# A change to a kernel

A Trainium2 kernel in raw Bass. Each change is traced through the code before it is run; then its result is given, and at the end why.

## The inputs

The reference program's inputs, by name, type and shape:

~~~text
x: float32 [4, 256, 256]
ctx_2048: float32 [4, 256, 256]
itok_BxS_13_99985: int32 [4, 256]
L0_attn_Wq: float32 [256, 256]
L0_attn_Wk: float32 [256, 256]
L0_attn_Wv: float32 [256, 256]
L0_attn_Wo: float32 [256, 256]
L0_xattn_gamma: float32 []
L0_ffn_w_up: float32 [512, 256]
L0_ffn_w_down: float32 [256, 512]
L1_attn_Wq: float32 [256, 32, 64]
L1_attn_bq: float32 [32, 64]
L1_attn_Wk: float32 [256, 8, 64]
L1_attn_bk: float32 [8, 64]
L1_attn_Wv: float32 [256, 8, 64]
L1_attn_bv: float32 [8, 64]
L1_attn_Wo: float32 [32, 64, 256]
L1_attn_bo: float32 [256]
L1_attn_sinks: float32 [32]
L1_ffn_gate_w: float32 [32, 256]
L1_ffn_Wg: float32 [32, 256, 96]
L1_ffn_Wu: float32 [32, 256, 96]
L1_ffn_Wd: float32 [32, 96, 256]
L1_ffn_cWg: float32 [16, 256, 128]
L1_ffn_cWu: float32 [16, 256, 128]
L1_ffn_cWd: float32 [16, 128, 256]
~~~

## The kernel

This version passes the check below. Parts that the changes do not touch are left out, as marked.

~~~python
import numpy as np
import concourse.bass as bass
from concourse import mybir
from contextlib import ExitStack
F32 = mybir.dt.float32
F32R = mybir.dt.float32r
BF16 = mybir.dt.bfloat16
U32 = mybir.dt.uint32
ALU = mybir.AluOpType
ACT = mybir.ActivationFunctionType
AX = mybir.AxisListType
B, S, D = 4, 256, 256
P = 128
NT = B * S // P
KD = D // P
H0, DK0 = 16, 16
HX, DX = 8, 32
I0 = 512
H1, HKV, D1 = 32, 8, 64
NQ1, NKV1 = H1 * D1, HKV * D1
NE, INTER = 32, 96
NC, CINTER = 16, 128
TOPK = 4
# ... lines 24 to 26 left out
NSORT = (NT * P + B * (P - 1)) // P
# ... lines 28 to 32 left out
MAGIC = 12582912.0
# ... lines 34 to 38 left out
class Chain:
    def __init__(self, eng, sem):
        self.eng, self.sem, self.n = eng, sem, 0
    def link(self, ins):
        self.n += 1
        ins.then_inc(self.sem, 1)
        self.eng.wait_ge(self.sem, self.n)
class Store:
    def __init__(self, nc, stack, passing=True):
        self.nc, self.stack, self.passing = nc, stack, passing
    def sb(self, name, shape, dt=F32):
        return self.stack.enter_context(self.nc.sbuf_tensor(name, shape, dt))
    def ps(self, name, shape, dt=F32):
        return self.stack.enter_context(self.nc.psum_tensor(name, shape, dt))
    spent = []
    def sem(self, name):
        sem = self.nc.alloc_semaphore(name)
        if self.passing:
            Store.spent.append(sem)
        return sem
# ... lines 59 to 64 left out
        self.groups, self.rows, self.q, self.k, self.v, self.out, self.merged = groups, rows, q, k, v, out, merged
def head_attention(nc, c, name, heads, *, mask=None, scale=1.0, sinks=None, new_sinks=()):
    slots = 2 * heads.groups
    R = heads.rows
    LT = 2
    with ExitStack() as stack:
        st = Store(nc, stack)
# ... lines 72 to 84 left out
        shifted = st.sem(name + "_shifted")
# ... lines 86 to 88 left out
        normed = st.sem(name + "_normed")
# ... lines 90 to 92 left out
        mixed = st.sem(name + "_mixed")
        stored = st.sem(name + "_stored")
# ... lines 95 to 151 left out
        def _(dve):
            def peak(t):
                dve.wait_ge(scored, t + 1)
                if mask is not None:
                    need(dve, expd, 4 * (t - 1))
                    for n in range(4):
                        first = sinks(t // 2, 2 * (t % 2) + n // 2, 1) if sinks is not None else 3.0e38
# ... lines 159 to 192 left out
        def _(act):
            def exps(t):
# ... lines 195 to 198 left out
                for n in range(4):
                    act.wait_ge(maxed, 4 * t + n + 1)
                    src = Sm[:, t % 2, n, 0:width] if mask is not None else psS[:, 2 * (t % 2) + n // 2, n % 2, :]
                    nc.scalar.activation(Pr[:, t % 4, n, :], src, ACT.Exp, bias=nm[:, t % 2, n:n + 1],
                                         scale=scale if mask is None else -1.0,
# ... lines 204 to 215 left out
        def _(pool):
            def sink(t):
                need(pool, expd, 4 * (t - 1))
                first = sinks(t // 2, 2 * (t % 2), 2)
                pool.tensor_copy(Sm[:, t % 2, :, S].rearrange("p (u t) -> p u t", u=2),
                                 first.unsqueeze(2).to_broadcast([P, 2, 2])).then_inc(sunk, 1)
            def norm(t):
                pool.wait_ge(recip, t + 1)
                p = Pr[:, t % 4, :, 0:S]
                pool.tensor_tensor(p, p, rd[:, t % 2, :].unsqueeze(2).to_broadcast([P, 4, S]),
                                   ALU.mult).then_inc(normed, 1)
# ... lines 227 to 233 left out
class Norm:
    def __init__(self, nc, consts, st, name, R=None):
        self.nc = nc
        self.R = st.sb(name + "_R", [P, NT, D]) if R is None else R
        self.stats = st.sb(name + "_stats", [P, NT, 6])
        self.mv = st.sb(name + "_mv", [P, NT, 2])
        self.std = st.sb(name + "_std", [P, NT])
        self.rstd = st.sb(name + "_rstd", [P, NT])
# ... lines 242 to 245 left out
        self.normed = st.sem(name + "_normed")
    def begin(self, dve):
        self.chain = Chain(dve, self.chain_sem)
    def stat(self, t, last=None):
        self.chain.link(self.nc.vector.bn_stats(self.stats[:, t, :], self.R[:, t, :]))
        done = self.nc.vector.bn_aggr(self.mv[:, t, :], self.stats[:, t, :])
        if t == NT - 1 if last is None else last:
            done.then_inc(self.has_var, 1)
# ... lines 254 to 260 left out
    def root(self, act):
        act.wait_ge(self.has_var, 1)
        self.nc.scalar.activation(self.std[:, :], self.mv[:, :, 1], ACT.Sqrt,
                                  bias=self.eps[:, 0:1]).then_inc(self.has_std, 1)
    def apply(self, dve, out):
        dve.wait_ge(self.has_std, 1)
        self.chain.link(self.nc.vector.reciprocal(self.rstd[:, :], self.std[:, :]))
        for t in range(NT):
            self.nc.vector.tensor_scalar(out[:, t, :], self.R[:, t, :], self.mv[:, t, 0:1],
                                         self.rstd[:, t:t + 1], ALU.subtract,
                                         ALU.mult).then_inc(self.normed, 1)
def staggered(stages, count=NT):
    for time in range(count + len(stages) - 1):
        for s in reversed(range(len(stages))):
            if 0 <= time - s < count and stages[s] is not None:
                stages[s](time - s)
class Ternary:
    def __init__(self, st):
        self.TU = st.sb("TU", [P, KD, I0], BF16)
        self.TD = st.sb("TD", [P, I0 // P, D], BF16)
        self.scale = st.sb("w_scale", [P, 2])
def project_0(nc, c, XT, W0, QT, KT, V, WU, WD, identb, ternary, loads, load_w0, load_rest):
    QK = 4 * P
    with ExitStack() as stack:
        st = Store(nc, stack)
        ps = st.ps("p0_ps", [P, 2, 512])
        psV = st.ps("p0_psV", [P, 2, 512])
# ... lines 288 to 291 left out
        wtmp = st.sb("p0_wtmp", [P, 2, 1024])
        wabs = st.sb("p0_wabs", [P, 2])
        winv = st.sb("p0_winv", [P, 2])
# ... lines 295 to 300 left out
        v_made = st.sem("p0_v_made")
        v_kept = st.sem("p0_v_kept")
        w_abs = st.sem("p0_w_abs")
        w_mean = st.sem("p0_w_mean")
        order = st.sem("p0_dve")
# ... lines 306 to 310 left out
        def _(pe):
            def turn(t):
                pe.wait_ge(roped, 2 * t + 2)
                need(pe, kept, t - 1)
                for a in range(2):
                    rows = padded[:, t % 2, a].rearrange("p h d -> p (h d)")
                    for g in range(4):
                        last = nc.tensor.transpose(psT[:, t % 2, a, g * P:(g + 1) * P],
                                                   rows[:, g * P:(g + 1) * P], c["ident"])
                last.then_inc(turned, 1)
            pe.wait_ge(loads["w0"], 16)
            for t in range(NT):
                pe.wait_ge(loads["xT%d" % (t // 4)], 16)
                need(pe, rot, 3 * (t - 1))
                for k in range(KD):
                    last = nc.tensor.matmul(ps[:, t % 2, :], XT[:, k, t * P:(t + 1) * P], W0[:, k, 0:QK],
# ... lines 327 to 332 stand in the diff
                last.then_inc(v_made, 1)
# ... lines 334 to 345 stand in the diff
                dve.wait_ge(made, t + 1)
                need(dve, roped, 2 * (t - 1))
                nc.vector.tensor_tensor(T1[:, t % 2, :].rearrange("p (r j) -> p r j", j=8),
                                        ps[:, t % 2, :].rearrange("p (r j) -> p r j", j=8),
                                        c["cos0"][:, t % 2, :].unsqueeze(1).to_broadcast([P, 64, 8]),
                                        ALU.mult).then_inc(rot, 1)
                out = T2[:, t % 2, :].rearrange("p (a e h j) -> p e a h j", a=2, e=2, h=H0)
                src = ps[:, t % 2, :].rearrange("p (a e h j) -> p e a h j", a=2, e=2, h=H0)
                for e in range(2):
                    nc.vector.tensor_tensor(
                        out[:, e], src[:, 1 - e],
                        c["sin0"][:, t % 2, e, :].unsqueeze(1).unsqueeze(1).to_broadcast([P, 2, H0, 8]),
                        ALU.mult).then_inc(rot, 1)
                if t == 3:
                    dve.wait_ge(loads["wff"], 32)
# ... lines 361 to 380 stand in the diff
            pool.memset(V[:], 0.0).then_inc(cleared, 1)
            pool.wait_ge(cleared, 1)
# ... lines 383 to 393 left out
        def _(act):
# ... lines 395 to 403 left out
            for t in range(NT):
                act.wait_ge(v_made, t + 1)
                out = V.rearrange("p (b g) k (h d) -> p b g k h d", g=4, h=4)[:, t // 2, :, t % 2, :, 0:DK0]
                nc.scalar.activation(out, psV[:, t % 2, 0:D].rearrange("p (g h d) -> p g h d", g=4, h=4),
                                     ACT.Copy).then_inc(v_kept, 1)
# ... lines 409 to 411 left out
class Layer0Plan:
    LAG = 2
    def __init__(self):
        order = (("self", 0), ("self", 1), ("self", 2), ("self", 3), ("cross", 0), ("cross", 1), ("cross", 2),
# ... lines 416 to 434 left out
def layer_0(nc, c, X, QT, KT, V, AT, WO0, CTX, CT, GM, loads):
# ... lines 436 to 438 left out
    with ExitStack() as stack:
        st = Store(nc, stack)
        R = st.sb("l0_R", [P, NT, D])
# ... lines 442 to 449 left out
        mv = st.sb("l0_mv", [P, 2, NT, 2])
        var = st.sb("l0_var", [P, 2, NT])
        rstd = st.sb("l0_rstd", [P, 2, NT])
# ... lines 453 to 462 left out
        def _(pe):
            def score(t):
# ... lines 465 to 470 left out
                for qt in range(2):
                    for u in range(2):
                        n = 2 * (t % 2) + u
                        rows = slice(n * 32, (n + 1) * 32)
# ... lines 475 to 482 left out
            def turn(t):
                pe.wait_ge(s["normed"], t + 1)
# ... lines 485 to 491 left out
                            last = nc.tensor.transpose(psT[:, u, at:at + P], p, c["ident"])
                        else:
                            last = nc.tensor.matmul(psT[:, u, at:at + P], p, c["ident"], start=True, stop=True)
                    last.then_inc(s["turned"], 1)
            def mix(t):
# ... lines 497 to 504 left out
                for n in range(4):
                    rows = slice(n * 32, (n + 1) * 32)
# ... lines 507 to 541 left out
        def _(dve):
# ... lines 543 to 575 left out
                    nc.vector.tensor_copy(AT[:, 4 * b + g, :], psO[:, unit % 2, 0:S]).then_inc(s["stored"], 1)
# ... lines 577 to 586 left out
            def take(i):
# ... lines 588 to 591 left out
                nc.vector.tensor_tensor(R[:, 2 * b:2 * b + 2, :], psO[:, unit % 2, :].rearrange("p (t d) -> p t d", t=2),
                                        X[:, 2 * b:2 * b + 2, :], ALU.add).then_inc(s["stored"], 1)
                dve.wait_ge(s["stored"], unit + 1)
# ... lines 595 to 603 left out
            def apply(which, b):
                dve.wait_ge(s["has_rstd"], roots.index((which, b)) + 1)
                for t in (2 * b, 2 * b + 1):
                    nc.vector.tensor_scalar(X[:, t, :], R[:, t, :], mv[:, which, t, 0:1], rstd[:, which, t:t + 1],
                                            ALU.subtract, ALU.mult).then_inc(s["cross_x" if which else "self_x"], 1)
# ... lines 609 to 631 left out
        def _(act):
            def exps(t):
                need(act, s["turned"], 2 * (t - 3))
                need(act, s["recip"], t - 1)
                for n in range(4):
                    act.wait_ge(s["maxed"], 4 * t + n + 1)
                    n_keys = plan.keys(t, n % 2)
                    nc.scalar.activation(Pr[:, t % 4, n, 0:n_keys], Sm[:, t % 2, n, 0:n_keys], ACT.Exp,
                                         bias=nm[:, t % 2, n:n + 1], scale=-1.0, accum_out=den[:, t % 2, n:n + 1]).then_inc(s["expd"], 1)
            def keep(t):
                act.wait_ge(s["turned"], 2 * t + 1)
                i = t // 2
                if i >= 2:
                    act.wait_ge(s["mixed"], plan.unit[i - 2] + 1)
# ... lines 646 to 653 left out
        def _(pool):
            link = Chain(pool, s["rooted"]).link
            def norm(t):
# ... lines 657 to 664 left out
                last.then_inc(s["normed"], 1)
            def root(n):
                which, b = roots[n]
                pool.wait_ge(s["has_var"], n + 1)
                tiles = slice(2 * b, 2 * b + 2)
# ... lines 670 to 685 left out
        self.index = st.sb("or_index", [P, NSORT, 2], U32)
        self.owner = st.sb("or_owner", [1, NOWN], mybir.dt.int32)
def output_1(nc, c, X, QT, WO1, BO1, TOK, order, unsorted, stored, W_in, w_in, loads):
    with ExitStack() as stack:
        st = Store(nc, stack)
        E = B
# ... lines 692 to 695 left out
        ln = Norm(nc, c, st, "o1")
# ... lines 697 to 702 left out
        first = st.sb("or_first", [P, E])
# ... lines 704 to 710 left out
        in_place = st.sb("or_in_place", [P, NT, P], F32R)
        number = st.sb("or_number", [P, NSORT])
        empty = st.sb("or_empty", [P, NSORT])
# ... lines 714 to 726 stand in the diff
                pe.wait_ge(s["own"], 1)
                mine = own.rearrange("p t e -> p (t e)")
                nc.tensor.matmul(psR[:, 0:NT * E], c["before"], mine, start=True, stop=True)
                nc.tensor.matmul(psR[:, NT * E:2 * NT * E], c["ones"], mine, start=True,
                                 stop=True).then_inc(s["ranked"], 1)
            def invert():
                pe.wait_ge(s["owned"], 1)
                nc.tensor.matmul(psN[0:1, 0:NOWN], owner[:, 0:1], c["ident"][0:NOWN, 0:NOWN],
# ... lines 735 to 754 left out
        def _(pool):
            pool.wait_ge(s["located"], 1)
            pool.tensor_tensor(in_tile[:, :, :], in_tile[:, :, :].bitcast(F32),
                               c["pairs"][:, 0:NT].unsqueeze(2).to_broadcast([P, NT, NSORT + 1]),
                               ALU.mult).then_inc(s["numbered"], 1)
        @block.vector
        def _(dve):
# ... lines 762 to 766 left out
            def own_experts():
# ... lines 768 to 775 left out
                nc.vector.tensor_tensor(own[:, :, :], ge[:, :, 0:E], ge[:, :, 1:E + 1],
                                        ALU.subtract).then_inc(s["own"], 1)
# ... lines 778 to 807 left out
                link(nc.vector.tensor_scalar(over[:, :], end[0:NOWN, :], c["pairs"][0:NOWN, 0:1], None, ALU.is_lt))
# ... lines 809 to 831 left out
            for t in range(NT):
                dve.wait_ge(s["made"], t + 1)
                nc.vector.tensor_tensor(ln.R[:, t, :], ps[:, t % 4, 0:D], X[:, t, :],
                                        ALU.add).then_inc(s["taken"], 1)
                dve.wait_ge(s["taken"], t + 1)
                ln.stat(t)
# ... lines 838 to 840 left out
                    indices()
            ln.apply(dve, X)
# ... lines 843 to 848 stand in the diff
        TU, TD, wsc = ternary.TU, ternary.TD, ternary.scale
        xt = st.sb("ff_xt", [P, KD, P])
# ... lines 851 to 853 left out
        hr = st.sb("ff_hr", [P, I0])
        h = st.sb("ff_h", [P, I0])
# ... lines 856 to 875 left out
        ln = Norm(nc, c, st, "ff")
# ... lines 877 to 879 left out
        ident, identb = c["ident"], c["identb"]
# ... lines 881 to 948 left out
        def _(act):
# ... lines 950 to 954 left out
            def round1(t):
                act.wait_ge(s["q1"], t + 1)
                need(act, s["q1T"], t)
                nc.scalar.activation(q1b[:, :], q1[:, :], ACT.Copy, bias=-MAGIC).then_inc(s["q1b"], 1)
# ... lines 959 to 963 left out
            def relu(t):
                act.wait_ge(s["up"], t + 1)
                nc.scalar.activation(hr[:, :], psU[:, :], ACT.Relu,
                                     scale=dq[:, 0, t:t + 1]).then_inc(s["hr"], 1)
# ... lines 968 to 1053 left out
def project_1(nc, c, X, W1, BQK, BV, QT, KT, V, loads):
    PAIRS1 = HKV // 4 + HKV
    with ExitStack() as stack:
        st = Store(nc, stack)
        XT = st.sb("p1_XT", [P, KD, NT * P])
        T = st.sb("p1_T", [P, 2, 4, 512])
        E = st.sb("p1_E", [P, 3, 2, 512])
        ps = st.ps("p1_ps", [P, 3, 2, 512])
        psX = st.ps("p1_psX", [P, KD, 2 * P])
        psV = st.ps("p1_psV", [P, 512])
# ... lines 1064 to 1071 left out
        v_kept = st.sem("p1_v_kept")
# ... lines 1073 to 1088 left out
        def move(queue, e, moved):
            for i, (n, g) in enumerate(jobs):
                queue.wait_ge(roped, 2 * i + 1 + e)
# ... lines 1092 to 1142 left out
        def _(dve):
            def value(t):
                dve.wait_ge(v_made, t + 1)
                out = V.rearrange("p (v b) k d -> p v b k d", b=B)[:, :, t // 2, t % 2, :]
                nc.vector.tensor_tensor(out, psV.rearrange("p (v d) -> p v d", v=HKV),
                                        BV.rearrange("p (v d) -> p v d", v=HKV), ALU.add).then_inc(v_kept, 1)
# ... lines 1149 to 1165 left out
        def _(pool):
            for i in range(len(jobs)):
                pool.wait_ge(turned, i + 1)
                need(pool, moved_e[i % 3], landed(i - 3))
                pool.tensor_tensor(E[:, i % 3, 0, :], T[:, i % 2, 0, :], T[:, i % 2, 2, :],
                                   ALU.subtract).then_inc(roped, 1)
# ... lines 1172 to 1178 stand in the diff
        xg = st.sb("te_xg", [P, NSORT, D])
        xt = st.sb("te_xt", [P, 2, KD, P])
        sg = st.sb("te_sg", [P, 2, D])
# ... lines 1182 to 1185 left out
        R = st.sb("te_R", [P, NT, D + 2])
        std = st.sb("te_std", [P, NT])
        rstd = st.sb("te_rstd", [P, NT])
# ... lines 1189 to 1194 left out
        psL = st.ps("te_psL", [P, 512])
        gathered = [st.sem("te_gathered%d" % k) for k in range(NSORT)]
        back = [st.sem("te_back%d" % g) for g in range(G)]
# ... lines 1198 to 1214 stand in the diff
                    in_offset=bass.IndirectOffsetOnAxis(ap=order.index[:, k, 0:1], axis=0),
                    bounds_check=NT * P - 1, oob_is_err=True).then_inc(gathered[k], 16)
            for k in range(NSORT):
                pool.wait_ge(s["mixed"], k + 1)
                pool.indirect_dma_start(
                    out=mixed, out_offset=bass.IndirectOffsetOnAxis(ap=order.index[:, k, 1:2], axis=0),
# ... lines 1221 to 1223 left out
        def _(pe):
# ... lines 1225 to 1236 left out
            def x_turn(k):
                pe.wait_ge(gathered[k], 16)
# ... lines 1239 to 1259 left out
            def z_turn(g):
                pe.wait_ge(s["normed"], 2 * g + 2)
                need(pe, s["zt"], g - 1)
                for t in range(2):
                    for kk in range(KD):
                        last = nc.tensor.transpose(psX[:, g % 2, (2 * t + kk) * P:(2 * t + kk + 1) * P],
                                                   X[:, 2 * g + t, kk * P:(kk + 1) * P], c["ident"][:, :])
                last.then_inc(s["zT"], 1)
            def logit(g):
                pe.wait_ge(s["zt"], g + 1)
                if g == 0:
                    pe.wait_ge(loads["gate"], 16)
                for t in range(2):
                    for kk in range(KD):
# ... lines 1274 to 1280 stand in the diff
                act.wait_ge(s["xT"], k + 1)
                need(act, s["h"], k - 1)
                nc.scalar.activation(xt[:, k % 2], psX[:, k % 2, 0:D].rearrange("p (k t) -> p k t", k=KD),
# ... lines 1284 to 1294 left out
            def root(g):
                act.wait_ge(back[g], 16)
                nc.scalar.activation(std[:, 2 * g:2 * g + 2], R[:, 2 * g:2 * g + 2, D + 1], ACT.Sqrt,
                                     bias=c["eps"][:, 0:1]).then_inc(s["std"], 1)
# ... lines 1299 to 1305 left out
            for g in range(G):
                act.dma_start(R[:, 2 * g:2 * g + 2, :],
                              mixed[g * 2 * P:(g + 1) * 2 * P].rearrange("(t p) d -> p t d", p=P)
                              ).then_inc(back[g], 16)
# ... lines 1310 to 1318 left out
            act.wait_ge(s["logits"], G)
# ... lines 1320 to 1324 left out
        def _(dve):
            def gated(k):
                dve.wait_ge(s["sg"], k + 1)
                need(dve, s["aT"], k - 1)
                nc.vector.tensor_tensor(a[:, k % 2, :], psH[:, k % 2, 0:D], sg[:, k % 2, :],
                                        ALU.mult).then_inc(s["a"], 1)
            def take(k):
# ... lines 1332 to 1335 left out
                nc.vector.bn_stats(stats[:, k, :], y[:, k, 0:D]).then_inc(s["stat"], 1)
                dve.wait_ge(s["stat"], k + 1)
                nc.vector.bn_aggr(y[:, k, D:D + 2], stats[:, k, :]).then_inc(s["mixed"], 1)
            staggered([None, gated, None, take], NSORT)
            for g in range(G):
                pair = slice(2 * g, 2 * g + 2)
                dve.wait_ge(back[g], 16)
                dve.wait_ge(s["std"], g + 1)
                nc.vector.reciprocal(rstd[:, pair], std[:, pair]).then_inc(s["rstd"], 1)
                dve.wait_ge(s["rstd"], g + 1)
                for t in range(2 * g, 2 * g + 2):
                    nc.vector.tensor_scalar(X[:, t, :], R[:, t, 0:D], R[:, t, D:D + 1], rstd[:, t:t + 1],
                                            ALU.subtract, ALU.mult).then_inc(s["normed"], 1)
def route(nc, c, tiles):
    with ExitStack() as stack:
        st = Store(nc, stack)
# ... lines 1352 to 1354 left out
        top = st.sb("ro_top", [P, NT, 8])
# ... lines 1356 to 1360 left out
        before = st.sb("ro_before", [P, P], BF16)
        ones = st.sb("ro_ones", [P, P], BF16)
        full = st.sb("ro_full", [P, NE])
        ends = st.sb("ro_ends", [P, 2, NE + NE // 2])
        first = st.sb("ro_first", [P, NE])
# ... lines 1366 to 1409 left out
        def _(act):
            nc.scalar.activation(before[:, :], c["before"], ACT.Copy)
            nc.scalar.activation(ones[:, :], c["ones"], ACT.Copy).then_inc(s["bf16"], 1)
            act.wait_ge(s["shift"], 1)
# ... lines 1414 to 1416 left out
        def _(pool):
            for k in range(TOPK):
                which = slice(k * NT, (k + 1) * NT)
                pool.wait_ge(s["located"], k + 1)
                pool.tensor_tensor(in_tile[:, which, :], in_tile[:, which, :].bitcast(F32),
                                   c["pairs"][:, which].unsqueeze(2).to_broadcast([P, NT, NTILE]),
                                   ALU.mult).then_inc(s["numbered"], 1)
        @block.vector
        def _(dve):
# ... lines 1426 to 1442 left out
            nc.vector.tensor_reduce(nmx[:, :], lg[:, :, :], AX.X, ALU.max, negate=True).then_inc(s["shift"], 1)
# ... lines 1444 to 1462 left out
            link(nc.vector.tensor_scalar(over[:, :], end[0:NHALF, :], c["pairs"][0:NHALF, 0:1], None, ALU.is_lt))
# ... lines 1464 to 1488 left out
QSIZE, KSIZE, VSIZE = HKV * 2 * B * S, HKV * B * S, 32 * 2 * D1
class Weights:
    def __init__(self, room, spare):
        c_size = NC * KD * 2 * CINTER
        assert c_size + NE * D == QSIZE and NE * KD * 2 * INTER == KSIZE + VSIZE
        self.c_in = room[:, 0:c_size].rearrange("p (a n) -> p a n", n=2 * CINTER)
        self.w_out = room[:, c_size:QSIZE].rearrange("p (a n) -> p a n", n=D)
        self.w_in = room[:, QSIZE:].rearrange("p (a n) -> p a n", n=2 * INTER)
        self.c_out = spare.rearrange("p (a n) -> p a n", n=D)
        self.room = room
    def sums(self):
# ... lines 1500 to 1510 stand in the diff
        self.chunk = st.sb("ti_chunk", [1, NHALF], mybir.dt.int32)
        self.index = st.sb("ti_index", [P, NTILE, 2], U32)
        self.weight = st.sb("ti_weight", [P, TOPK, NT])
        self.total = st.sb("ti_total", [P, NT])
    def take(self, spare):
# ... lines 1516 to 1522 stand in the diff
        xt = st.sb("ex_xt", [P, 2, KD, P])
        sg = st.sb("ex_sg", [P, 2, INTER + CINTER])
# ... lines 1525 to 1527 left out
        picked = st.sb("ex_picked", [P, TOPK, NT, NE])
        w_in = st.sb("ex_w_in", [P, 2, KD, 2 * INTER])
        c_in = st.sb("ex_c_in", [P, 2, KD, 2 * CINTER])
        w_out = st.sb("ex_w_out", [P, 2, D])
# ... lines 1532 to 1538 stand in the diff
        psD = st.ps("ex_psD", [P, 2, 512])
        summed = (psX[:, 0, 0:D], psX[:, 1, 0:D], psG[:, 0, 0:D])
        gathered = [st.sem("ex_gathered%d" % i) for i in range(4)]
        scattered = [st.sem("ex_scattered%d" % i) for i in range(4)]
        s = {n: st.sem("ex_" + n) for n in (
# ... lines 1544 to 1550 stand in the diff
        block = stack.enter_context(nc.Block())
        def owner_of(owners, engine, table, count, half):
            at = half - half % 8
# ... lines 1554 to 1559 left out
            return k - lag if 0 <= k - lag < NTILE else None
        @block.gpsimd
        def _(pool):
# ... lines 1563 to 1568 stand in the diff
                    pool.indirect_dma_start(
                        out=xg[:, k % 4, :], out_offset=None, in_=rows,
                        in_offset=bass.IndirectOffsetOnAxis(ap=tiles.index[:, k, 0:1], axis=0),
                        bounds_check=NT * P - 1, oob_is_err=True).then_inc(gathered[k % 4], 16)
                j = lagging(k, LAG)
                if j is not None:
                    pool.wait_ge(s["ycopied"], j + 1)
                    pool.indirect_dma_start(
# ... lines 1577 to 1602 stand in the diff
            for k in range(NTILE + 3):
                if k < NTILE:
                    held[k] = (owner_of(owners, mybir.EngineType.PE, tiles.owner, NE, 2 * k),
                               owner_of(owners, mybir.EngineType.PE, tiles.chunk, NC, 2 * k))
                    pe.wait_ge(gathered[k % 4], 16 * (k // 4) + 16)
                    need(pe, s["xcopied"], k - 1)
                    for kk in range(KD):
                        last = nc.tensor.transpose(psX[:, k % 2, kk * P:(kk + 1) * P],
                                                   xg[:, k % 4, kk * P:(kk + 1) * P], c["ident"][:, :])
# ... lines 1612 to 1666 left out
            pe.wait_ge(s["spread"], 1)
            for n, t in enumerate(BY_MATRIX):
                pe.wait_ge(came[t], 16)
                nc.tensor.matmul(summed[n], c["ident"], X[:, t, :], start=True, stop=False)
# ... lines 1671 to 1673 left out
                last.then_inc(s["added"], 1)
        @block.scalar
        def _(act):
# ... lines 1677 to 1679 left out
            for k in range(NTILE + 3):
                if k < NTILE:
                    held[k] = owner_of(owners, mybir.EngineType.Activation, tiles.owner, NE, 2 * k + 1)
                    need(act, s["hidden"], k - 1)
                    nc.scalar.activation(w_in[:, k % 2],
                                         W.w_in[:, bass.ds(held[k] * KD, KD), :], ACT.Copy).then_inc(s["w_in"], 1)
# ... lines 1686 to 1696 left out
                if j is not None:
                    need(act, s["downed"], j - 1)
                    nc.scalar.activation(w_out[0:INTER, j % 2, :],
                                         W.w_out[0:INTER, bass.ds(held.pop(j), 1), :].rearrange("p a n -> p (a n)"),
                                         ACT.Copy).then_inc(s["w_out"], 1)
                j = lagging(k, 3)
                if j is not None:
# ... lines 1704 to 1717 stand in the diff
            owners, held = {}, {}
            dve.wait_ge(loads["c_in"], 16)
            dve.wait_ge(loads["c_out"], 16)
            for k in range(NTILE + 3):
                if k < NTILE:
                    held[k] = owner_of(owners, mybir.EngineType.DVE, tiles.chunk, NC, 2 * k + 1)
                    need(dve, s["hidden"], k - 1)
                    nc.vector.tensor_copy(c_in[:, k % 2],
                                          W.c_in[:, bass.ds(held[k] * KD, KD), :]).then_inc(s["c_in"], 1)
                j = lagging(k, 1)
                if j is not None:
# ... lines 1729 to 1732 left out
                    nc.vector.scalar_tensor_tensor(out=a[:, j % 2, 1, :],
                                                   in0=psG[:, j % 2, 2 * INTER + CINTER:2 * (INTER + CINTER)],
                                                   scalar=SMALL_SCALE, in1=sg[:, j % 2, INTER:],
                                                   op0=ALU.mult, op1=ALU.mult).then_inc(s["acted"], 1)
# ... lines 1737 to 1746 left out
            ln.begin(dve)
            link = ln.chain.link
            link(nc.vector.tensor_tensor(picked[:, :, :, :], tiles.sel[:, :, :, :],
                                         tiles.ex[:, :, :].unsqueeze(1).to_broadcast([P, TOPK, NT, NE]), ALU.mult))
# ... lines 1751 to 1794 stand in the diff
             causal=S, window=2 * S, cos1=S, sin1=S, nothing=S, eps=1, power=1, large=1)
def decoder(nc, x, xT, ctx, ctxT, tok, w0, wo0, gamma, wu, wd, had, w1, bqk, bv, wo1, bo1, sinks, gate,
            w_in, w_out, c_in, c_out, table, out):
    stack = ExitStack()
    with stack:
        Store.spent.clear()
        top = Store(nc, stack, passing=False)
        X = top.sb("X", [P, NT, D])
        TB = top.sb("table", [P, sum(TABLE.values())])
        identb = top.sb("identb", [P, P], BF16)
        CT = top.sb("CT", [P, B, KD, D])
        TOK = top.sb("TOK", [P, NT], mybir.dt.int32)
        GM = top.sb("GM", [P, 1])
        order = Order(top)
        tiles = Tiles(top)
        loads = {n: top.sem("load_" + n) for n in (
# ... lines 1811 to 1816 stand in the diff
        pairs = nc.dram_tensor("pairs", (TOPK * NT * P, D), F32, kind="Internal").ap()
        c, at = {}, 0
# ... lines 1819 to 1832 left out
        with ExitStack() as layer0:
# ... lines 1834 to 1839 left out
            ternary = Ternary(l0)
            with ExitStack() as attn0:
# ... lines 1842 to 1846 left out
                with ExitStack() as proj0:
# ... lines 1848 to 1852 left out
                    def load_rest(sp):
# ... lines 1854 to 1863 left out
                        sp.dma_start(CT[:], ctxT.rearrange("b (k p) s -> p (b k) s", p=P)).then_inc(loads["ctxT"], 16)
                        sp.dma_start(HAD[:], had.rearrange("(k p) o -> p k o", p=P)).then_inc(loads["had"], 16)
                        sp.dma_start(TOK[:], tok).then_inc(loads["tok"], 16)
                        sp.dma_start(GM[:], gamma.to_broadcast([P, 1])).then_inc(loads["gamma"], 16)
                        sp.dma_start(SK[:], sinks.to_broadcast([P, H1])).then_inc(loads["sinks"], 16)
                        sp.dma_start(BO1[:], bo1.to_broadcast([P, D])).then_inc(loads["bo1"], 16)
# ... lines 1870 to 1874 left out
        room = ea.sb("room", [P, QSIZE + KSIZE + VSIZE])
        spare = W1.rearrange("p k n -> p (k n)")
        W = Weights(room, spare[:, 0:NC * D])
        with ExitStack() as layer1:
# ... lines 1879 to 1883 left out
            with ExitStack() as proj1:
                BQK = Store(nc, proj1).sb("BQK", [P, 20])
                BV = Store(nc, proj1).sb("BV", [P, NKV1])
                with nc.Block() as block:
                    @block.sync
                    def _(sp):
                        sp.dma_start(BQK[:], bqk).then_inc(loads["bias1"], 16)
                        sp.dma_start(BV[:], bv.to_broadcast([P, NKV1])).then_inc(loads["bias1"], 16)
# ... lines 1892 to 1900 left out
            def sinks_of(g, n, count):
                first = (g // B) * 4 + n
# ... lines 1903 to 1910 left out
            output_1(nc, c, X, QT1, WO1, BO1, TOK, order, unsorted, stored, W.w_in, w_in, loads)
        tiles.take(spare[:, NC * D:])
# ... lines 1913 to 1930 stand in the diff
    part = np.arange(P)
    inv0 = f(1.0) / f(10000.0) ** (np.arange(0, DK0, 2, dtype=f) / f(DK0))
# ... lines 1933 to 1940 left out
    values = dict(
        ident=np.eye(P), ones=np.ones((P, P)),
        slots=np.tile(np.arange(P), (P, 1)), before=part[:, None] < part,
        pairs=np.arange(TOPK * NT) * P + part[:, None] + 1,
# ... lines 1945 to 1954 left out
def arrays_of(inputs):
# ... lines 1956 to 1960 left out
    flat = lambda a: a.reshape(D, -1)
# ... lines 1962 to 1993 left out
~~~

## The check

Each version is built for the chip and then run in the instruction-level simulator with its race detector on. The run must end, and the outputs must be finite and agree with the reference within bounds. A version can fail by a data race, a semaphore race, a deadlock, NaN or inf, wrong values, a read of memory that it has not written, or a refusal by the build. The simulator fills memory that was never written with NaN and refuses most reads of bytes that still belong to an earlier tile.

## Change 1, to the kernel above

~~~diff
--- before.py
+++ after.py
@@ -327,6 +327,12 @@
                                             start=(k == 0), stop=(k == KD - 1))
                 last.then_inc(made, 1)
                 need(pe, v_kept, t - 1)
+                if t == 5:
+                    pe.wait_ge(w_abs, 1)
+                    nc.tensor.matmul(psV[:, 1, D:D + 2], c["ones"], wabs[:, :], start=True,
+                                     stop=True).then_inc(w_mean, 1)
+                if t == 7:
+                    pe.wait_ge(order, 1)
                 for k in range(KD):
                     last = nc.tensor.matmul(psV[:, t % 2, 0:D], XT[:, k, t * P:(t + 1) * P], W0[:, k, QK:QK + D],
                                             start=(k == 0), stop=(k == KD - 1))
@@ -334,12 +340,26 @@
                 if t > 0:
                     turn(t - 1)
             turn(NT - 1)
-            pe.wait_ge(w_abs, 1)
-            pe.wait_ge(v_kept, NT)
-            nc.tensor.matmul(psV[:, 0, 0:2], c["ones"], wabs[:, :], start=True, stop=True).then_inc(w_mean, 1)
         @block.vector
         def _(dve):
             flat = [WU.rearrange("p k n -> p (k n)"), WD.rearrange("p k n -> p (k n)")]
+            link = Chain(dve, order).link
+            def scale_weights():
+                dve.wait_ge(w_mean, 1)
+                link(nc.vector.tensor_scalar(ternary.scale[:, :], psV[:, 1, D:D + 2], 1.0 / (D * I0), 1e-5,
+                                             ALU.mult, ALU.max))
+                link(nc.vector.reciprocal(winv[:, :], ternary.scale[:, :]))
+                for j in range(2):
+                    last = nc.vector.tensor_scalar(wtmp[:, j, :], flat[j], winv[:, j:j + 1], 1.0, ALU.mult, ALU.min)
+                link(last)
+            def clip_weights():
+                for j in range(2):
+                    last = nc.vector.tensor_scalar(wtmp[:, j, :], wtmp[:, j, :], -1.0, MAGIC, ALU.max, ALU.add)
+                link(last)
+            def round_weights():
+                for j in range(2):
+                    out = (ternary.TU, ternary.TD)[j][:, :, :].rearrange("p k n -> p (k n)")
+                    nc.vector.tensor_scalar(out, wtmp[:, j, :], MAGIC, None, ALU.subtract)
             dve.wait_ge(loads["consts"], 16)
             nc.vector.tensor_copy(identb[:], c["ident"])
             for t in range(NT):
@@ -361,20 +381,8 @@
                     for j, w in enumerate(flat):
                         last = nc.vector.tensor_reduce(wabs[:, j:j + 1], w, AX.X, ALU.add, apply_absolute_value=True)
                     last.then_inc(w_abs, 1)
-            link = Chain(dve, order).link
-            dve.wait_ge(w_mean, 1)
-            link(nc.vector.tensor_scalar(ternary.scale[:, :], psV[:, 0, 0:2], 1.0 / (D * I0), 1e-5,
-                                         ALU.mult, ALU.max))
-            link(nc.vector.reciprocal(winv[:, :], ternary.scale[:, :]))
-            for j in range(2):
-                last = nc.vector.tensor_scalar(wtmp[:, j, :], flat[j], winv[:, j:j + 1], 1.0, ALU.mult, ALU.min)
-            link(last)
-            for j in range(2):
-                last = nc.vector.tensor_scalar(wtmp[:, j, :], wtmp[:, j, :], -1.0, MAGIC, ALU.max, ALU.add)
-            link(last)
-            for j in range(2):
-                out = (ternary.TU, ternary.TD)[j][:, :, :].rearrange("p k n -> p (k n)")
-                nc.vector.tensor_scalar(out, wtmp[:, j, :], MAGIC, None, ALU.subtract)
+                if t >= 5:
+                    (scale_weights, clip_weights, round_weights)[t - 5]()
         @block.gpsimd
         def _(pool):
             pool.memset(padded[:], 0.0)
@@ -714,13 +722,14 @@
         s = {n: st.sem("o1_" + n) for n in ("made", "taken", "own", "ranked", "owned", "located", "placed",
                                            "numbered", "rowed", "ordered")}
         block = stack.enter_context(nc.Block())
+        def keep_rows(queue, t):
+            queue.wait_ge(ln.normed, t + 1)
+            queue.dma_start(unsorted[t * P:(t + 1) * P], X[:, t, :]).then_inc(stored, 16)
         @block.sync
         def _(sp):
             sp.dma_start(W_in, w_in).then_inc(loads["w_in"], 16)
-            for g in range(NT // 2):
-                sp.wait_ge(ln.normed, 2 * g + 2)
-                sp.dma_start(unsorted[g * 2 * P:(g + 1) * 2 * P].rearrange("(t p) d -> p t d", p=P),
-                             X[:, 2 * g:2 * g + 2, :]).then_inc(stored, 16)
+            for t in range(0, NT, 2):
+                keep_rows(sp, t)
         @block.tensor
         def _(pe):
             def rank():
@@ -843,6 +852,8 @@
         @block.scalar
         def _(act):
             ln.root(act)
+            for t in range(1, NT, 2):
+                keep_rows(act, t)
 def feed_forward_0(nc, c, X, HAD, ternary, loads):
     with ExitStack() as stack:
         st = Store(nc, stack)
@@ -1172,7 +1183,7 @@
                 need(pool, moved_o[i % 3], landed(i - 3))
                 pool.tensor_tensor(E[:, i % 3, 1, :], T[:, i % 2, 3, :], T[:, i % 2, 1, :],
                                    ALU.add).then_inc(roped, 1)
-def token_experts(nc, c, X, CT, GW, tiles, order, load_weights, loads, unsorted, stored, mixed, rows):
+def token_experts(nc, c, X, CT, GW, tiles, order, load_weights, loads, unsorted, stored, mixed, rows, in_rows):
     with ExitStack() as stack:
         st = Store(nc, stack)
         G = NT // 2
@@ -1198,17 +1209,16 @@
         scattered = st.sem("te_scattered")
         s = {n: st.sem("te_" + n) for n in ("xT", "xt", "h", "sg", "a", "aT", "at", "down", "taken", "stat", "mixed",
                                            "std", "rstd", "normed", "zT", "zt", "logits")}
-        in_rows = st.sem("te_in_rows")
         block = stack.enter_context(nc.Block())
         @block.sync
         def _(sp):
-            load_weights(sp, gathered, back)
-            sp.wait_ge(s["normed"], NT)
-            sp.dma_start(rows.rearrange("(t p) d -> p t d", p=P), X[:]).then_inc(in_rows, 16)
-            sp.wait_ge(in_rows, 16)
+            def hand_over(sp):
+                sp.wait_ge(s["normed"], NT)
+                sp.dma_start(rows.rearrange("(t p) d -> p t d", p=P), X[:]).then_inc(in_rows, 16)
+            load_weights(sp, gathered, hand_over)
         @block.gpsimd
         def _(pool):
-            pool.wait_ge(stored, 16 * G)
+            pool.wait_ge(stored, 16 * NT)
             for k in range(NSORT):
                 pool.indirect_dma_start(
                     out=xg[:, k, :], out_offset=None, in_=unsorted,
@@ -1274,7 +1284,7 @@
                         last = nc.tensor.matmul(psL[:, (2 * g + t) * NE:(2 * g + t + 1) * NE], zT[:, g % 2, t, kk, :],
                                                 GW[:, kk, :], start=(kk == 0), stop=(kk == KD - 1))
                 last.then_inc(s["logits"], 1)
-            staggered([z_turn, logit], G)
+            staggered([z_turn, None, logit], G)
         @block.scalar
         def _(act):
             def keep_xt(k):
@@ -1500,11 +1510,14 @@
         n = NT * TOPK * D
         return (self.room[:, 0:n].rearrange("p (t k d) -> p t k d", t=NT, k=TOPK),
                 self.room[:, n:n + NT * D].rearrange("p (t d) -> p t d", t=NT))
+    def diagonals(self):
+        n = len(BY_MATRIX) * TOPK * P
+        return self.room[:, NT * (TOPK + 2) * D:NT * (TOPK + 2) * D + n].rearrange("p (n k q) -> p n k q", k=TOPK, q=P)
     def residual(self):
         first = NT * (TOPK + 1) * D
         return self.room[:, first:first + NT * D].rearrange("p (t d) -> p t d", t=NT)
 LAG = 6
-BY_POOL, BY_VECTOR, BY_MATRIX = (1, 3), ((0, 2), (4,)), (5, 6, 7)
+BY_VECTOR, BY_MATRIX = (0, 1, 4, 5, 7), (2, 3, 6)
 class Tiles:
     def __init__(self, st):
         self.owner = st.sb("ti_owner", [1, NHALF], mybir.dt.int32)
@@ -1516,7 +1529,7 @@
         n = NT * NE
         self.lg, self.sc, self.ex = (spare[:, i * n:(i + 1) * n].rearrange("p (t e) -> p t e", t=NT) for i in range(3))
         self.sel = spare[:, 3 * n:(3 + TOPK) * n].rearrange("p (k t e) -> p k t e", k=TOPK, t=NT)
-def experts(nc, c, X, tiles, W, rows, pairs, out, loads):
+def experts(nc, c, X, tiles, W, rows, in_rows, pairs, out, loads):
     with ExitStack() as stack:
         st = Store(nc, stack)
         xg = st.sb("ex_xg", [P, 4, D])
@@ -1532,7 +1545,8 @@
         c_out = st.sb("ex_c_out", [P, 2, D])
         G, Z = W.sums()
         ln = Norm(nc, c, st, "co", R=W.residual())
-        diag = st.sb("co_diag", [P, len(BY_MATRIX), TOPK, P])
+        shift = st.sb("co_shift", [P, NT])
+        diag = W.diagonals()
         psX = st.ps("ex_psX", [P, 2, 512])
         psG = st.ps("ex_psG", [P, 2, 512])
         psA = st.ps("ex_psA", [P, 2, 512])
@@ -1544,7 +1558,7 @@
             "padded",
             "w_in", "c_in", "w_out", "c_out",
             "xturned", "xcopied", "hidden", "gated", "acted", "aturned", "acopied", "downed", "ycopied",
-            "spread", "scaled", "order", "summed", "added")}
+            "weighted", "spread", "scaled", "added", "shifted", "applied")}
         came = [st.sem("co_came%d" % t) for t in range(NT)]
         written = st.sem("co_written")
         view = pairs.rearrange("(k t p) d -> t p k d", k=TOPK, p=P)
@@ -1563,6 +1577,7 @@
             for n in range(2):
                 last = pool.memset(a[:, n, 0, :], 0.0)
             last.then_inc(s["padded"], 1)
+            pool.wait_ge(in_rows, 16)
             for k in range(NTILE + LAG):
                 if k < NTILE:
                     need(pool, s["xturned"], k - 3)
@@ -1577,26 +1592,18 @@
                         out=pairs, out_offset=bass.IndirectOffsetOnAxis(ap=tiles.index[:, j, 1:2], axis=0),
                         in_=y[:, j % 4, :], in_offset=None, bounds_check=TOPK * NT * P - 1,
                         oob_is_err=False).then_inc(scattered[j % 4], 16)
-            link = Chain(pool, s["order"]).link
-            for n, t in enumerate(BY_POOL):
-                pool.wait_ge(s["scaled"], n + 1)
-                for k in range(TOPK):
-                    last = pool.tensor_tensor(ln.R[:, t, :], X[:, t, :] if k == 0 else ln.R[:, t, :],
-                                              G[:, t, k, :], ALU.add)
-                    if k < TOPK - 1:
-                        link(last)
-                last.then_inc(s["summed"], 1)
         @block.sync
         def _(sp):
             for v in range(4):
                 sp.wait_ge(scattered[v], 16 * (NTILE // 4))
             for t in range(NT):
                 sp.dma_start(G[:, t], view[t]).then_inc(came[t], 16)
-            for n in range(2):
-                sp.wait_ge(ln.normed, 4 * n + 4)
-                sp.dma_start(out[4 * n:4 * n + 4].rearrange("t p d -> p t d"),
-                             Z[:, 4 * n:4 * n + 4, :]).then_inc(written, 16)
-            sp.wait_ge(written, 32)
+            for first in range(0, NT, 2):
+                sp.wait_ge(ln.normed, sum(1 for t in BY_VECTOR if t < first + 2))
+                sp.wait_ge(s["applied"], max(1, sum(1 for t in BY_MATRIX if t < first + 2)))
+                sp.dma_start(out[first:first + 2].rearrange("t p d -> p t d"),
+                             Z[:, first:first + 2, :]).then_inc(written, 16)
+            sp.wait_ge(written, 64)
         @block.tensor
         def _(pe):
             held, owners = {}, {}
@@ -1704,14 +1711,18 @@
                     act.wait_ge(s["downed"], j + 1)
                     need(act, scattered[j % 4], 16 * (j // 4))
                     nc.scalar.activation(y[:, j % 4, :], psD[:, j % 2, 0:D], ACT.Copy).then_inc(s["ycopied"], 1)
-            act.wait_ge(s["spread"], 1)
-            for t in BY_POOL:
+            act.wait_ge(s["weighted"], 1)
+            for t in BY_VECTOR:
                 act.wait_ge(came[t], 16)
                 for k in range(TOPK):
                     last = nc.scalar.activation(G[:, t, k, :], G[:, t, k, :], ACT.Copy,
                                                 scale=tiles.weight[:, k, t:t + 1])
                 last.then_inc(s["scaled"], 1)
             ln.root(act)
+            act.wait_ge(s["shifted"], 1)
+            for n, t in enumerate(BY_MATRIX):
+                nc.scalar.activation(Z[:, t, :], summed[n], ACT.Identity, bias=shift[:, t:t + 1],
+                                     scale=ln.rstd[:, t:t + 1]).then_inc(s["applied"], 1)
         @block.vector
         def _(dve):
             dve.wait_ge(s["padded"], 1)
@@ -1751,44 +1762,44 @@
             link(nc.vector.tensor_reduce(tiles.weight[:, :, :], picked[:, :, :, :], AX.X, ALU.add))
             link(nc.vector.tensor_reduce(tiles.total[:, :], tiles.weight.rearrange("p k t -> p t k"), AX.X, ALU.add))
             link(nc.vector.reciprocal(tiles.total[:, :], tiles.total[:, :]))
-            link(nc.vector.tensor_tensor(tiles.weight[:, :, :], tiles.weight[:, :, :],
-                                         tiles.total[:, :].unsqueeze(1).to_broadcast([P, TOPK, NT]), ALU.mult))
-            first = BY_MATRIX[0]
-            nc.vector.tensor_tensor(
-                diag.rearrange("p n k q -> p k n q"),
-                c["ident"].unsqueeze(1).unsqueeze(1).to_broadcast([P, TOPK, len(BY_MATRIX), P]),
-                tiles.weight[:, :, first:first + len(BY_MATRIX)].unsqueeze(3).to_broadcast(
-                    [P, TOPK, len(BY_MATRIX), P]), ALU.mult).then_inc(s["spread"], 1)
-            source = {t: ln.R[:, t, :] for t in range(NT)}
+            nc.vector.tensor_tensor(tiles.weight[:, :, :], tiles.weight[:, :, :],
+                                    tiles.total[:, :].unsqueeze(1).to_broadcast([P, TOPK, NT]),
+                                    ALU.mult).then_inc(s["weighted"], 1)
+            dve.wait_ge(s["weighted"], 1)
+            for n, t in enumerate(BY_MATRIX):
+                last = nc.vector.tensor_tensor(
+                    diag[:, n], c["ident"].unsqueeze(1).to_broadcast([P, TOPK, P]),
+                    tiles.weight[:, :, t].unsqueeze(2).to_broadcast([P, TOPK, P]), ALU.mult)
+            last.then_inc(s["spread"], 1)
+            source = {t: ln.R[:, t, :] for t in BY_VECTOR}
             source.update({t: summed[n] for n, t in enumerate(BY_MATRIX)})
-            def stat(t, last):
+            def stat(t, last=False):
                 link(nc.vector.bn_stats(ln.stats[:, t, :], source[t]))
                 done = nc.vector.bn_aggr(ln.mv[:, t, :], ln.stats[:, t, :])
                 if last:
                     done.then_inc(ln.has_var, 1)
-            for group in BY_VECTOR:
-                for t in group:
-                    dve.wait_ge(came[t], 16)
-                for k in range(TOPK):
-                    for t in group:
-                        last = nc.vector.scalar_tensor_tensor(
-                            out=ln.R[:, t, :], in0=G[:, t, k, :], scalar=tiles.weight[:, k, t:t + 1],
-                            in1=X[:, t, :] if k == 0 else ln.R[:, t, :], op0=ALU.mult, op1=ALU.add)
-                    link(last)
-                for t in group:
-                    stat(t, False)
-            dve.wait_ge(s["summed"], 1)
-            stat(BY_POOL[0], False)
-            dve.wait_ge(s["added"], 1)
-            stat(BY_MATRIX[0], False)
-            dve.wait_ge(s["summed"], 2)
-            stat(BY_POOL[1], False)
-            for n, t in enumerate(BY_MATRIX[1:], 2):
-                dve.wait_ge(s["added"], n)
-                stat(t, n == len(BY_MATRIX))
+            def add(t):
+                dve.wait_ge(s["scaled"], BY_VECTOR.index(t) + 1)
+                link(nc.vector.tensor_tensor(G[:, t, 0:2, :], G[:, t, 0:2, :], G[:, t, 2:4, :], ALU.add))
+                link(nc.vector.tensor_tensor(ln.R[:, t, :], G[:, t, 0, :], X[:, t, :], ALU.add))
+                link(nc.vector.tensor_tensor(ln.R[:, t, :], G[:, t, 1, :], ln.R[:, t, :], ALU.add))
+                stat(t)
+            def added(t, last=False):
+                dve.wait_ge(s["added"], BY_MATRIX.index(t) + 1)
+                stat(t, last)
+            add(0)
+            add(1)
+            added(2)
+            add(4)
+            added(3)
+            add(5)
+            add(7)
+            added(6, last=True)
             dve.wait_ge(ln.has_std, 1)
             link(nc.vector.reciprocal(ln.rstd[:, :], ln.std[:, :]))
-            for t in range(NT):
+            nc.vector.scalar_tensor_tensor(out=shift[:, :], in0=ln.mv[:, :, 0], scalar=-1.0, in1=ln.rstd[:, :],
+                                           op0=ALU.mult, op1=ALU.mult).then_inc(s["shifted"], 1)
+            for t in BY_VECTOR:
                 nc.vector.tensor_scalar(Z[:, t, :], source[t], ln.mv[:, t, 0:1], ln.rstd[:, t:t + 1],
                                         ALU.subtract, ALU.mult).then_inc(ln.normed, 1)
 TABLE = dict(ident=P, ones=P, slots=P, before=P, pairs=TOPK * NT, past=1, cos0=16, sin0=32,
@@ -1811,6 +1822,7 @@
             "x", "xT0", "xT1", "w0", "consts", "ctx", "ctxT", "tok", "gamma", "wo0", "wff", "had", "w1",
             "bias1", "wo1", "sinks", "bo1", "gate", "w_in", "c_in", "w_out", "c_out")}
         stored = top.sem("stored")
+        in_rows = top.sem("in_rows")
         rows = nc.dram_tensor("rows", (NT * P, D), F32, kind="Internal").ap()
         unsorted = nc.dram_tensor("unsorted", (NT * P, D), F32, kind="Internal").ap()
         mixed = nc.dram_tensor("mixed", (NT * P, D + 2), F32, kind="Internal").ap()
@@ -1913,18 +1925,18 @@
         with ExitStack() as moe:
             m = Store(nc, moe)
             GW = m.sb("GW", [P, KD, NE])
-            def load_weights(sp, gathered, back):
+            def load_weights(sp, gathered, hand_over):
                 sp.dma_start(GW[:], gate.rearrange("(k p) e -> p k e", p=P)).then_inc(loads["gate"], 16)
                 for arrived in gathered:
                     sp.wait_ge(arrived, 16)
                 sp.dma_start(W.c_in, c_in).then_inc(loads["c_in"], 16)
-                for arrived in back:
-                    sp.wait_ge(arrived, 16)
+                hand_over(sp)
                 sp.dma_start(W.w_out[0:INTER], w_out).then_inc(loads["w_out"], 16)
                 sp.dma_start(W.c_out, c_out).then_inc(loads["c_out"], 16)
-            token_experts(nc, c, X, CT, GW, tiles, order, load_weights, loads, unsorted, stored, mixed, rows)
+            token_experts(nc, c, X, CT, GW, tiles, order, load_weights, loads, unsorted, stored, mixed, rows,
+                          in_rows)
             route(nc, c, tiles)
-            experts(nc, c, X, tiles, W, rows, pairs, out, loads)
+            experts(nc, c, X, tiles, W, rows, in_rows, pairs, out, loads)
         early.close()
 def constants():
     f = np.float32
~~~

### Trace

1. Inventory, in diff order.
- project_0 PE: the mean matmul moves from the tail to `t == 5`, into `psV[:, 1, D:D + 2]`; there is a new wait `order >= 1` at `t == 7`.
- project_0 DVE: the ternary scaling becomes three helpers, run at t = 5, 6, 7. They touch `wtmp`, `winv`, `TU`, `TD`.
- output_1: the stores of `unsorted` become eight DMAs, even tiles on SP and odd tiles on ACT, on `stored`.
- token_experts: `in_rows` comes from outside, `hand_over` sits inside `load_weights`, `stored` is awaited at 16*NT, and the stagger is `[z_turn, None, logit]`.
- Weights and experts: `diag` moves into `room`; there are new `shift`, `weighted`, `shifted`, `applied`; the tile split is 5 vector and 3 matrix; the pool sums are removed; the output goes out in four DMAs.

2. Does the moved mean matmul have its input? `pe.wait_ge(w_abs, 1)` meets the increment DVE makes at t = 3 after `loads["wff"]`. PE reaches t = 5 needing rot >= 12, which is DVE's t = 0..3 work issued before the wff wait. DVE at t = 5 needs made >= 6, which PE increments before it waits for w_abs. At t = 7 PE waits order >= 1, made by DVE after its t = 5 step. No cycle.

3. Is bank 1 free when the mean matmul writes? `need(pe, v_kept, t - 1)` at t = 5 gives v_kept >= 4, so ACT's copies of t = 0..3 are done, tile 3 in bank 1 included. ACT's copy of tile 4 uses bank 0. The write itself is clear.

4. Who reads it, and what writes the same bank meanwhile? `psV` is [P, 2, 512] fp32, so index 1 is one 2 KiB bank. After `.then_inc(w_mean, 1)` PE goes on at once, with t = 5 != 7, to `nc.tensor.matmul(psV[:, t % 2, 0:D], ...)` for t = 5, which is bank 1, all 128 partitions, columns 0..255, with start=True. DVE's scale_weights does `dve.wait_ge(w_mean, 1)` and then reads `psV[:, 1, D:D + 2]`, columns 256..257 of the same bank. Is anything between PE's t = 5 V matmuls and that read? DVE waits made >= 6 and w_mean >= 1, both incremented before those V matmuls. PE waits `order` only at t = 7. So the two accesses are unordered. The PSUM page of the Trainium skill says a TensorE write and a VectorE read in one bank and quadrant at once collide, even at disjoint columns. The columns being separate does not close this.

5. Do the data survive otherwise? The same page says start clears bits over the bank but not data, so columns 256..257 keep the mean. The value is right if no collision occurs. ACT's read of tile 5 in bank 1 may also run beside DVE's read, another pair on one bank. Whether two reads are tolerated by the check is left open here. A write against a read is a different pair.

6. Does the t = 7 wait cover tile 7 only? It orders V matmul t = 7 after the first linked DVE instruction, order = 1. Tile 5's write stays uncovered. The finding of step 4 stands.

7. DVE helpers: scale linked, reciprocal linked, the last of each of the first two pairs linked; `wtmp` is read at t = 6 after the link at t = 5, and at t = 7 after the link at t = 6. Every input has its writer.

8. output_1: eight DMAs times 16 = 128 = 16*NT, so pool waits the full total. The rows `t*P..` match `X[:, t, :]`. ACT's `ln.root` comes before its normed waits, and `apply` on DVE increments 8 times. The full-sum wait leaves no ambiguity over which queue arrives first.

9. token_experts: `hand_over` waits normed = 8, which implies all `back` values, so w_out loads no earlier than before. The `in_rows` wait moved to pool, ahead of the gathers from `rows`; X is not written afterwards in printed lines. Stagger: the order is z0, z1, logit0, z2, logit1, z3, logit2, logit3. logit0 precedes z2, so a zT slot of depth 2 is freed in time. ACT's zt copy lines are left out.

10. `diag` placement: offset 8*6*256 = 12288, length 3*4*128 = 1536, end 13824. c_size = 16*2*256 = 8192, so `w_out` covers 8192..16384. Diag therefore lies on the w_out weights of experts 16..21. G is 0..8192, Z 8192..10240, R 10240..12288, with no overlap there. Is DVE's diag write ordered after ACT's last `W.w_out[0:INTER, bass.ds(held.pop(j), 1), :]` read? DVE waits only its own chain and `weighted`, also its own. Formerly the first DVE write in this region was `ln.R`, after `came[t]`, hence after every scatter. ACT's copy for the last tile waits `downed`, and nothing printed on DVE waits for `s["w_out"]` or the final `downed`. Lines 1729 to 1732 and 1737 to 1746 are left out, so this is a second probable race with two unseen stretches.

11. Tail: G tiles are scaled by ACT after `weighted` and `came`; DVE adds wait scaled 1..5 in the order 0, 1, 4, 5, 7, matching BY_VECTOR. `added` 2, 3, 6 meet 1, 2, 3. has_var comes from tile 6, the last stat. PE writes summed[1] while DVE reads summed[0]: these are separate banks.

12. Output: for first = 0: normed 2, applied 1; for 2: normed 2, applied 2; for 4: normed 4, applied 2; for 6: normed 5, applied 3. Each pair is covered, and written = 64 fits four DMAs. `shift` is read after `shifted`, which follows the linked reciprocal.

13. Weighing: there is no deadlock, no wrong count, and no illegal operand seen. The bank 1 clash at t = 5 is unordered on every schedule and met first; the diag overlap on w_out is next. Both fall under data race. The remaining doubt is whether a disjoint-column bank overlap is reported, and what the hidden DVE lines wait for. The forecast is a race.

Verdict before the run: it fails with a data race (chance of passing: 14 in 100).

### Result

The version failed with a data race.

~~~text
PsumBankConflict: PSUM bank conflict (core 0): DVE READ(p0_psV) and the earlier PE WRITE(p0_psV) both use PSUM bank 3, partitions 0-31, and nothing orders them: the earlier instruction is PE instruction #57 and engine DVE is only synchronized with PE instructions through #55.
Prior Instruction I-147 :  PE Matmult out=[dt.float32@p0_psV_set+512:[[1024, 128], [1, 256]]] in=[dt.float32@W0_set+1280:[[1536, 128], [1, 256]], dt.float32@XT_set+1664:[[2048, 128], [1, 128]]] start_tensor_calc=False stop_tensor_calc=True tile_size=(128, 128) tile_position=(0, 0)  update:S[p0_v_made]++1
Current Instruction I-239 : DVE TensorScalarPtr wait:S[p0_w_mean]>=1 out=[dt.float32@w_scale_set:[[2, 128], [1, 2]]] in=[dt.float32@p0_psV_set+768:[[1024, 128], [1, 2]], 0.00000762939453125, 0.00001] op0=AluOpType.mult reverse0=False op1=AluOpType.max reverse1=False apply_transpose=False is_tensor_scalar_addr=False is_scalar_tensor_tensor=False is_tensor_tensor_scan=False negate_second_output=False  update:S[p0_dve]++1
~~~

## Trying a fix

Step 4 found it: PE #57 is tile 5's second V matmul (XT offset 1664 = 1024 + 5*128), and DVE I-239 reads offset 768 in its bank. Moving the `order` wait directly after the mean matmul orders both; the second edit mends step 10's overlap.

~~~diff
--- before.py
+++ after.py
@@ -332,5 +332,4 @@
                     nc.tensor.matmul(psV[:, 1, D:D + 2], c["ones"], wabs[:, :], start=True,
                                      stop=True).then_inc(w_mean, 1)
-                if t == 7:
                     pe.wait_ge(order, 1)
                 for k in range(KD):
@@ -1767,4 +1766,5 @@
                                     ALU.mult).then_inc(s["weighted"], 1)
             dve.wait_ge(s["weighted"], 1)
+            dve.wait_ge(s["downed"], NTILE)
             for n, t in enumerate(BY_MATRIX):
                 last = nc.vector.tensor_tensor(
~~~

PE now starts tile 5's V matmuls only after DVE has read the mean, and ACT's copy of tile 5 follows through `v_made`. DVE's t = 5 step needs `made` 6 and `roped` 8, likely both reachable without those matmuls, so no cycle is expected. The `downed` wait needs one increment per tile, as ACT's `j + 1` wait implies. A later fault hidden by the early stop is the main risk; a pass is likelier than not. Chance of passing: 75 in 100.

The patched version passed the check.

The run confirms that the patched version passes the simulator's check; it was not run on a chip. The moved wait cures the bank fault: PE holds tile 5's V matmuls and `turn(4)` until DVE's first linked instruction is done. "the second edit mends step 10's overlap" is unproven: that hunk was not run alone, rests on left-out lines such as those before `ln.begin(dve)`, and may only add order.

## Why change 1 failed

The rule is the PSUM page's, in the Trainium skill: accesses of two engines to one bank and quadrant have to be kept apart even at disjoint columns. Before the change, the mean matmul came after `pe.wait_ge(v_kept, NT)` and was the last PE instruction of this block, so no later matmul met DVE's read.

On a chip, that page says, a TensorE write that overlaps a VectorE read there raises `PSUM_COLLISION` and mostly gives the reader wrong data. Whether the two overlap here is a matter of timing, and was not run.

The trace in hindsight. The forecast of a race was right, by the right cause: steps 4 and 6 decide the case and hold.

Step 10 calls the `diag` overlap "a second probable race". Its arithmetic holds (12288 to 13824, experts 16 to 21), but an overlap of bytes is a race only if the accesses are unordered, and that rests on left-out lines. The failing run stopped before that code, and the patched version waits for `downed` there, so neither run shows that the race was real.

Step 5 left open whether two reads are "tolerated by the check". The printed runs do not settle it: the PSUM page counts such reads as a collision on a chip, and in the patched version ACT's copy of tile 5 follows DVE's read through `order` and `v_made`. Step 13's doubt over disjoint columns is settled: they are reported.

To carry over. When a small matmul is slipped into spare columns of a rotating PSUM bank, check that the next matmul into the same bank and quadrant, even at other columns, waits for the other engine's read, and that earlier readers there are done before the small matmul writes.
